# A change to a kernel

A Trainium2 kernel in raw Bass. Each change is traced through the code before it is run; then its result is given, and at the end why.

## The inputs

From the reference program:

~~~python
kernel_name = 'mk_metaformer_d4_conv_nchw256_r4_1cf09a'
~~~

The reference program's inputs, by name, type and shape:

~~~text
x: float32 [16, 64, 16, 16]
L0_conv_conv_up_w: float32 [32, 64, 3, 3]
L0_conv_conv_up_b: float32 [32]
L0_conv_centroids: float32 [32, 64]
L0_conv_upfc_w: float32 [64, 2048]
L0_conv_upfc_b: float32 [64]
L0_conv_t1_w: float32 [64, 128, 1, 1]
L0_conv_t1_b: float32 [64]
L0_conv_t2_w: float32 [64, 64, 1, 1]
L0_conv_t2_b: float32 [64]
L0_ffn_attention_mask: float32 [8, 1, 1, 1024]
L0_ffn_wr: float32 [64, 1]
L0_ffn_br: float32 [1]
L0_ffn_w1: float32 [64, 256]
L0_ffn_b1: float32 [256]
L0_ffn_w2: float32 [256, 64]
L0_ffn_b2: float32 [64]
L1_conv_w1: float32 [32, 64]
L1_conv_w2: float32 [64, 32]
L1_conv_w_enc: float32 [1, 64]
L1_conv_b_enc: float32 [1]
L1_ffn_gate_w: float32 [64, 16]
L1_ffn_gate_b: float32 [16]
L1_ffn_w1: float32 [16, 64, 128]
L1_ffn_w2: float32 [16, 64, 128]
L1_ffn_w3: float32 [16, 128, 64]
L2_conv_wq: float32 [128, 64]
L2_conv_wdw: float32 [64, 1, 3, 3]
L2_conv_wpw: float32 [256, 64]
L2_conv_wout: float32 [64, 128]
L2_conv_bout: float32 [64]
L2_ffn_Wr: float32 [64, 8]
L2_ffn_br: float32 [8]
L2_ffn_ln_g: float32 [8, 64]
L2_ffn_ln_b: float32 [8, 64]
L2_ffn_W1: float32 [8, 64, 256]
L2_ffn_b1: float32 [8, 256]
L2_ffn_W2: float32 [8, 256, 64]
L2_ffn_b2: float32 [8, 64]
L3_conv_w: float32 [64, 64, 3, 3]
L3_ffn_Wr: float32 [64, 8]
L3_ffn_br: float32 [8]
L3_ffn_W1: float32 [8, 64, 128]
L3_ffn_b1: float32 [8, 128]
L3_ffn_W2: float32 [8, 128, 64]
L3_ffn_b2: float32 [8, 64]
L3_ffn_gamma: float32 [64]
L3_ffn_beta: float32 [64]
~~~

## The kernel

This version passes the check below. Parts that the changes do not touch are left out, as marked.

~~~python
from contextlib import ExitStack, contextmanager
import concourse.bass as bass
from concourse import mybir
F32 = mybir.dt.float32
F32R = mybir.dt.float32r
I32 = mybir.dt.int32
ALU = mybir.AluOpType
ACT = mybir.ActivationFunctionType
X_AXIS = mybir.AxisListType.X
P = 128
B, C, H, W = 16, 64, 16, 16
PIX = H * W
TOK = B * PIX
NT = TOK // P
G = 4
TG = NT // G
# ... lines 17 to 19 left out
NCHUNK = TOK // CHUNK
# ... lines 21 to 26 left out
E2, H2 = 8, 256
# ... lines 28 to 30 left out
def build(nc, a, out):
    ctx = ExitStack()
    with ctx:
# ... lines 34 to 75 left out
        ps = ctx.enter_context(nc.psum_tensor("ps", [P, 8, 512], F32))
# ... lines 77 to 177 left out
        disp_dram = [nc.dram_tensor(f"disp_dram{ne}", [NCHUNK, ne, CHUNK], F32).ap() for ne in (E1, E2)]
# ... lines 179 to 190 left out
        route2 = [route(U[:, :, :], NT, E2)]
# ... lines 192 to 218 left out
        gw_6 = sb("gw_6", [P, E2])
        gw2_6 = sb("gw2_6", [P, 2, E2], F32R)
        b_gw_6 = sb("b_gw_6", [P, E2])
        lng_raw = sb("lng_raw", [E2, P])
        lnb_raw = sb("lnb_raw", [E2, C])
        lng = sb("lng", [P, E2])
        lnb = sb("lnb", [C, E2])
        b1_raw = sb("b1_raw", [2 * E2, P])
        b1_6 = sb("b1_6", [P, 2 * E2])
        b1_t = sb("b1_t", [P, 2 * E2])
        b2_6 = sb("b2_6", [P, E2 // 2])
        w1_raw = sb("w1_raw", [P, E2, H2], region="mid")
        w1_6 = sb("w1_6", [P, 2, E2, H2], F32R, region="mid")
        w1_whole = over("w1_whole", "w1_6", [P, 2, E2, H2])
        w2_6 = sb("w2_6", [P, E2, 2, C], region="late")
# ... lines 234 to 241 left out
        conv_copy = [sb(f"conv_copy{i}", [P, 2, PIX], region="last") for i in range(2)]
# ... lines 243 to 251 left out
        im = [sb(f"im{i}", [B, E3], region="last") for i in range(8)]
        i1 = [sb(f"i1_{i}", [B, 1], region="last") for i in range(4)]
# ... lines 254 to 265 left out
        w1_pick = [sb(f"w1_pick{i}", [P, 2, H3], region="last") for i in range(2)]
        w2_pick = [sb(f"w2_pick{i}", [P, C], region="last") for i in range(8)]
        gelu_buf = [hid_buf[i // 2][:, (i % 2) * PIX:(i % 2 + 1) * PIX] for i in range(8)]
        sum_copy = [sb(f"sum_copy{i}", [P, PIX], region="last") for i in range(2)]
# ... lines 270 to 303 left out
        def wwait(eng, key):
            eng.wait_ge(w_loaded[key][0], w_loaded[key][1])
# ... lines 306 to 322 left out
        def consts_pool(pool):
            plink(pool.memset(ident[:, :], 0.0))
            pool.affine_select(out=ident[:, :], in_=ident[:, :], compare_op=ALU.not_equal, fill=1.0, base=0,
# ... lines 326 to 334 left out
        s_cu, s_t, s_fc = [[sem(f"w_{part}_{step}") for step in ("ps", "copied")] for part in ("cu", "t", "fc")]
        def keep_clock(pe, bank, count, tile=None):
            tile = ones if tile is None else tile
            for _ in range(count):
                pe.matmul(ps[:, bank, 0:P], tile[:, :], tile[:, :], start=True, stop=True)
        def xt_tensor(pe):
            pe.wait_ge(s["ident"], 1)
            keep_clock(pe, 2, 5, ident)
# ... lines 343 to 352 left out
        def w0_tensor(pe):
            wwait(pe, "cu")
# ... lines 355 to 358 left out
            wwait(pe, "t1"); wwait(pe, "t2"); wwait(pe, "cent")
# ... lines 360 to 363 left out
            keep_clock(pe, 2, 11, ident)
        def fc_tensor(pe):
            wwait(pe, "fc")
# ... lines 367 to 421 left out
        def ln_norm(act, g, rstd_sem, u_sem, src=X, dst=None, by_dve=TG // 2):
            act.wait_ge(*rstd_sem(g + 1))
            for t in range(by_dve, TG):
                tt = g * TG + t
                last = act.activation(U[:, tt, :] if dst is None else dst[:, t, :], src[:, tt, :], ACT.Identity,
                                      bias=nmr[:, tt:tt + 1], scale=rstd[:, tt:tt + 1])
# ... lines 428 to 430 left out
        def chunk_stats(dve, i, src, ready, step):
# ... lines 432 to 437 left out
            elif step == 4:
# ... lines 439 to 451 left out
        def chunk_norm(act, i, rstd_sem, u_sem, src=X, dst=U):
            act.wait_ge(*rstd_sem(i + 1))
            for t in range(4):
                one = bass.ds(i * 4 + t, 1)
                last = act.activation(dst[:, one, :], src[:, one, :], ACT.Identity, bias=nmr[:, one], scale=rstd[:, one])
# ... lines 457 to 561 left out
        def c0_scalar(act):
            act.wait_ge(s["consts"], NCONST)
            wwait(act, "b_cu")
# ... lines 565 to 570 left out
                               ACT.Copy).then_inc(m["c0_xp"].sem, 1)
            def conv_out(g):
# ... lines 573 to 575 left out
                for r in range(2):
                    last = act.activation(convT[g % 2][:, r, :], ps[:, 2 + r, 0:PIX], ACT.Identity, bias=b_cu[:, :])
# ... lines 578 to 595 left out
        def c0_tensor(pe):
# ... lines 597 to 606 left out
            def conv(g):
                xp = padded_pair[g % 2][:, :, :].rearrange("p q (y x) -> p q y x", x=PADW)
                if g == 0:
                    keep_clock(pe, 2, 2, ident)
# ... lines 611 to 625 left out
            def logits_t(g):
# ... lines 627 to 630 left out
                keep_clock(pe, 6, 2, ident)
# ... lines 632 to 655 left out
            for g in range(G + 1):
# ... lines 657 to 660 left out
                if g == G:
                    keep_clock(pe, 1, 8)
                if g >= 1:
                    pool_up(g - 1)
                    if g == G - 1:
                        keep_clock(pe, 1, 3)
                    features(g - 1)
        def u_vector(dve):
# ... lines 669 to 701 left out
            wwait(dve, "b_fc")
# ... lines 703 to 705 left out
            wwait(dve, "b_t1")
# ... lines 707 to 716 left out
        def u_tensor(pe):
            pe.wait_ge(*m["c0_cv"](G))
            fc_tensor(pe)
            keep_clock(pe, 1, 4)
# ... lines 721 to 726 left out
            keep_clock(pe, 1, 3)
# ... lines 728 to 739 left out
            keep_clock(pe, 1, 4)
# ... lines 741 to 785 left out
        def t_scalar(act):
            act.wait_ge(*m["u_vd"](1))
            wwait(act, "b_t2")
            def first(g):
# ... lines 790 to 792 left out
                for r in range(2):
                    last = act.activation(mlp_hid[g % 2][:, r, :], ps[:, T_HID[g % 2][r], 0:PIX], ACT.Relu, bias=V[:, g, r:r + 1])
                last.then_inc(m["t_h"].sem, 1)
            def second(g):
# ... lines 797 to 799 left out
                for q in range(2):
                    last = act.activation(mlp_out[g % 2][:, q, :], ps[:, 4 + q, 0:PIX], ACT.Relu, bias=b_t2[:, :])
# ... lines 802 to 839 left out
        def ln_tensor(pe, fs_sem, ps_sem, ft_sem, first_wait=(), then=None, fill=None):
            for g in range(G):
                pe.wait_ge(*fs_sem(g + 1))
                if g >= 1:
                    pe.wait_ge(*ft_sem(2 * g))
                else:
                    for sem_, v in first_wait:
                        pe.wait_ge(*sem_(v))
                transpose_tiles(pe, tok_split[g % 2], (0, 1), ps_sem)
                if fill:
                    fill(pe, g)
                if g >= 1 and then:
                    then(g - 1)
            if then:
                pe.wait_ge(*ft_sem(2 * G))
                then(G - 1)
# ... lines 856 to 881 left out
        def f_vector(dve):
# ... lines 883 to 911 left out
            dve.sem_inc(m["v_last"].sem, 1)
        def f_weights(dve):
            wwait(dve, "wr0")
# ... lines 915 to 920 left out
        def f_scalar(act):
# ... lines 922 to 930 left out
            wwait(act, "f2")
            wwait(act, "b_f2")
            def gelu(u):
                for r in range(2):
# ... lines 935 to 937 left out
                    act.activation(ffn_hid[u % 4][:, r, :], ps[:, HID0[u % 2] + r, :], ACT.Gelu_apprx_tanh,
                                   bias=b_f1[:, u % 2:u % 2 + 1]).then_inc(m["f_h"].sem, 1)
            def move(g):
# ... lines 941 to 943 left out
                act.activation(ffn_outT[g % 2][:, :], ps[:, 4, :], ACT.Identity, bias=b_f2[:, :]).then_inc(m["f_y"].sem, 1)
# ... lines 945 to 954 left out
        def f_tensor(pe):
            def pairs(g):
                if g >= 2:
                    pe.wait_ge(*m["f_ft"](g - 1))
                elif g == 0:
                    pe.wait_ge(*m["x1"](G - 1))
                    keep_clock(pe, 0, 11)
                    pe.wait_ge(*m["x1"](G))
                    pe.wait_ge(*m["t_h"](G))
                if g >= 1:
                    keep_clock(pe, g % 2, 2)
# ... lines 966 to 984 left out
            wwait(pe, "f2")
            wwait(pe, "f1")
# ... lines 987 to 1040 left out
        def v_consts(dve):
# ... lines 1042 to 1050 left out
            wwait(dve, "wenc")
# ... lines 1052 to 1089 left out
        def v_scalar(act):
# ... lines 1091 to 1093 left out
            wwait(act, "wenc")
            act.activation(ba[0][:, :, :].rearrange("p b k -> p (b k)"), ps[0:C, 1, 0:C], ACT.Sigmoid,
                           bias=b_enc[:, :]).then_inc(m["v_a"].sem, 1)
# ... lines 1097 to 1099 left out
        def v_tensor(pe):
            wwait(pe, "l1w")
# ... lines 1102 to 1135 left out
        def router_tensor(pe, g, w2, ne, bank, done):
            for t in range(g * TG, (g + 1) * TG):
                at = t * 2 * ne
                last = pe.matmul(ps[:, bank + at // 512, at % 512:at % 512 + 2 * ne], tokT[:, t * P:(t + 1) * P],
                                 w2[:, :, :].rearrange("p h e -> p (h e)"), start=True, stop=True)
            last.then_inc(done.sem, 1)
# ... lines 1142 to 1147 left out
        def router_logits(dve, mm, rts, half, ne, bias, bank, rescale=None):
            rt, tiles = rts[half], NT // len(rts)
            r = [x[:, half * tiles:(half + 1) * tiles] for x in r8]
            dve.wait_ge(*mm["lg_ps"](G // len(rts) * (half + 1)))
# ... lines 1152 to 1156 left out
            vlink(dve.tensor_tensor(rt[0], rt[1], bcm(bias, tiles), ALU.add))
# ... lines 1158 to 1216 left out
        def add_weighed(pool, mm, pairs, between):
            pool.sem_inc(mm["acc"].sem, 1)
# ... lines 1219 to 1226 left out
        def weigh_wait(dve, mm, pairs, landed, i, p):
# ... lines 1228 to 1233 left out
            elif p <= 2:
# ... lines 1235 to 1241 left out
        e1 = signals((G, "var rstd fs xu"), (2, "dt_ps dt sub exp top"), (G, "lg_ps"), (NCHUNK, "ft_ps ft x"), (N1, "h_ps h2_ps"),
# ... lines 1243 to 1246 left out
        prep = signals((1, "filled moved bias_ps bias att"), (E2, "hi lo"))
# ... lines 1248 to 1258 left out
        def e1_weights_vector(dve):
            dve.wait_ge(s["consts"], NCONST)
            wwait(dve, "gw")
            vlink(dve.tensor_copy(gw2[:, 0, :], gw[:, :]))
            dve.tensor_tensor(gw2[:, 1, :], gw[:, :], gw2[:, 0, :].bitcast(F32), ALU.subtract).then_inc(s_gw, 1)
        def e1_weights_scalar(act, step):
            k, i = step // 4, step % 4
            if step == 0:
                wwait(act, "w12")
# ... lines 1268 to 1275 left out
        def e1_pool(pool):
            ln_pool(pool, 1e-5, e1["var"], e1["rstd"])
            hmask_pool(pool)
            for i in range(2):
                pool.memset(padded_img[i][:, :, :].bitcast(F32), 0.0).then_inc(m["d_edge"].sem, 1)
            def between(i, p):
                if i == 0 or (i == 1 and p == 1):
                    e = (PAIRS1 - 1) * i + p - 1
                    pool.wait_ge(*prep["hi"](e + 1))
                    pool.tensor_tensor(w1_6[:, 1, e, :], w1_whole[:, 1, e, :], w1_6[:, 0, e, :].bitcast(F32),
                                       ALU.subtract).then_inc(prep["lo"].sem, 1)
                if i >= 1 and p == 3:
                    chunk_rstd(pool, i - 1, eps_c, m["d_var"], m["d_rstd"])
            add_weighed(pool, e1, PAIRS1, between)
            chunk_rstd(pool, NCHUNK - 1, eps_c, m["d_var"], m["d_rstd"])
        def experts_back(pe, mm, pairs, i):
            pe.wait_ge(*mm["acc"](1 + (i + 1) * (pairs - 1)))
            pe.wait_ge(*mm["ta"](i + 1))
            for t in range(4):
                last = pe.transpose(ps[:, 7, t * P:(t + 1) * P], out_acc[:, t * P:(t + 1) * P], ident[:, :])
            last.then_inc(mm["t_ps"].sem, 1)
        def experts_sum(dve, mm, i):
            dve.wait_ge(*mm["t_ps"](i + 2))
            dve.tensor_reduce(out_sum[:, :, :], ps[:, 7, :].rearrange("p (t h c) -> p t c h", h=2, c=C), X_AXIS,
                              ALU.add).then_inc(mm["ta"].sem, 1)
        def experts_add(dve, mm, i):
            dve.wait_ge(*mm["ta"](i + 2))
            xs = X[:, bass.ts(i, 4), :]
            dve.tensor_tensor(xs, xs, out_sum[:, :, :], ALU.add).then_inc(mm["x"].sem, 1)
        def experts_finish(dve, mm, i):
            experts_sum(dve, mm, i)
            experts_add(dve, mm, i)
            dve.wait_ge(*mm["x"](i + 1))
        AT_WO, AT_B1 = 3 * INNER, 3 * INNER + C
        AT_LNG = AT_B1 + 2 * E2
        AT_LNB = AT_LNG + E2
        def prep_tensor(pe):
            wwait(pe, "datt")
            wwait(pe, "e2s")
            pe.transpose(ps[:, 6, AT_LNG:AT_LNG + E2], lng_raw[:, :], ident[0:E2, 0:E2])
            pe.transpose(ps[0:C, 6, AT_LNB:AT_LNB + E2], lnb_raw[:, :], ident[0:E2, 0:E2])
            pe.transpose(ps[0:C, 6, 0:INNER], wq_raw[:, :], ident[:, :])
            for k in range(2):
# ... lines 1319 to 1335 stand in the diff
            dve.wait_ge(s["ident"], 1)
            for h in range(2):
                hs = slice(h * C, (h + 1) * C)
                dve.tensor_copy(ident2[hs, :], ident[hs, hs])
            dve.tensor_copy(dw_hi[:, :], dw_raw[:, :])
            vlink(dve.tensor_copy(gw2_6[:, 0, :], gw_6[:, :]))
            dve.tensor_tensor(gw2_6[:, 1, :], gw_6[:, :], gw2_6[:, 0, :].bitcast(F32), ALU.subtract)
            vlink(dve.tensor_tensor(dw_lo[:, :], dw_raw[:, :], dw_hi[:, :].bitcast(F32), ALU.subtract))
        def place_tap(dve, t):
            dve.tensor_scalar(wdw[:, t, 0, :], ident2[:, :], dw_hi[:, t:t + 1].bitcast(F32), None, ALU.mult)
            dve.tensor_scalar(wdw[:, t, 1, :], ident2[:, :], dw_lo[:, t:t + 1], None, ALU.mult)
        def prep_vector(dve):
            dve.wait_ge(*prep["filled"](1))
            for h in range(2):
                hs = slice(h * C, (h + 1) * C)
                dve.tensor_copy(wq_t[hs, :], ps[0:C, 6, 0:INNER])
                dve.tensor_copy(wkv[hs, :, :].rearrange("p k i -> p (k i)"), ps[0:C, 6, INNER:3 * INNER])
            dve.tensor_copy(lng[:, :], ps[:, 6, AT_LNG:AT_LNG + E2])
            dve.tensor_copy(lnb[:, :], ps[0:C, 6, AT_LNB:AT_LNB + E2])
            dve.tensor_copy(b1_t[:, :], ps[:, 6, AT_B1:AT_B1 + 2 * E2])
            dve.tensor_copy(wo[:, :], ps[:, 6, AT_WO:AT_WO + C]).then_inc(prep["moved"].sem, 1)
            dve.wait_ge(*prep["moved"](1))
            vlink(dve.tensor_copy(wq[:, 0, :], wq_t[:, :]))
            dve.tensor_tensor(wq[:, 1, :], wq_t[:, :], wq[:, 0, :].bitcast(F32), ALU.subtract).then_inc(prep["att"].sem, 1)
        def prep_scalar(act, e):
            f = e // 2
            if e == 0:
                act.wait_ge(*prep["moved"](1))
                wwait(act, "e2w1")
            if e % 2 == 0:
                act.activation(w1_whole[:, 1, f, :], w1_raw[:, f, :], ACT.Copy, scale=lng[:, f:f + 1])
            else:
                act.activation(w1_6[:, 0, f, :], w1_raw[:, f, :], ACT.Copy, scale=lng[:, f:f + 1]).then_inc(prep["hi"].sem, 1)
        E1_BY_DVE = (0, 0, 0, TG // 2)
        def e1_front(dve, g):
            ln_norm_vector(dve, g, e1["rstd"], e1["xu"], by_dve=E1_BY_DVE[g])
            if g >= 2:
                dve.wait_ge(*e1["ft_ps"](2 * (g - 1)))
            split(dve, tok_split[g % 2], U[:, g * TG:(g + 1) * TG, :], e1["fs"])
        def e1_vector(dve):
# ... lines 1376 to 1378 left out
            dve.sem_inc(mm["m1"].sem, 2)
            dve.sem_inc(mm["w"].sem, 2)
            dve.sem_inc(mm["ta"].sem, 1)
# ... lines 1382 to 1396 left out
            def chunk(i, prev, taps=False):
                for e in range(E1):
# ... lines 1399 to 1408 left out
                    if taps:
                        if e == 3:
                            prep_taps(dve)
                        elif 4 <= e < 13:
                            place_tap(dve, e - 4)
                    if e % 4 == 3:
                        for p in (e // 2 - 3, e // 2 - 2):
                            if p >= 0:
                                weigh(i, p)
                            elif prev is not None:
# ... lines 1419 to 1431 left out
        def e1_scalar(act):
            mm = e1
            for g in range(G + 1):
                if g < G:
                    ln_norm(act, g, mm["rstd"], mm["xu"], by_dve=E1_BY_DVE[g])
                if g >= 1:
                    for j in (2 * g - 2, 2 * g - 1):
                        act.wait_ge(*mm["ft_ps"](j + 1))
                        act.activation(tokT[:, j * CHUNK:(j + 1) * CHUNK], ps[:, j % 2, :], ACT.Copy).then_inc(mm["ft"].sem, 1)
            act.sem_inc(mm["act"].sem, 2)
# ... lines 1442 to 1460 left out
        def e1_tensor(pe):
            mm = e1
            pe.wait_ge(s_gw, 1)
            def logits(g):
                if g == 0:
                    pe.wait_ge(*prep["moved"](1))
                if g == 2:
                    pe.wait_ge(*m["x3"](G))
                router_tensor(pe, g, gw2, E1, 6, mm["lg_ps"])
            def fill(pe, g):
                keep_clock(pe, 3, 8 if g == 0 else 3)
            pe.wait_ge(*m["x3"](2))
            keep_clock(pe, 3, 12)
            ln_tensor(pe, mm["fs"], mm["ft_ps"], mm["ft"], then=logits, fill=fill)
# ... lines 1475 to 1484 left out
            pe.sem_inc(mm["o_ps"].sem, 4)
            pe.sem_inc(mm["t_ps"].sem, 1)
            router_transpose(pe, mm, route1, 0, (5, 6))
            wwait(pe, "w3")
# ... lines 1489 to 1497 left out
            def chunk(i, prev):
                for e in range(E1):
# ... lines 1500 to 1505 left out
                    if e % 4 == 3:
                        if e >= 7:
                            outp(i, e // 4 - 1)
                        elif prev is not None:
# ... lines 1510 to 1517 left out
        sig5 = signals((G, "d_fs d_qe d_qn d_xo x5"), (3, "d_hm"), (2, "d_edge"), (1, "d_cw"),
                       (NCHUNK, "d_var d_rstd d_u d_ft_ps d_xp d_ql_ps d_ql d_qt_ps d_qt d_cv_ps d_kd d_k_ps d_km d_ke d_v_ps d_v d_kt_ps d_kt"),
# ... lines 1520 to 1528 left out
        def hmask_pool(pool):
# ... lines 1530 to 1532 left out
            pool.affine_select(out=hv, in_=hv, compare_op=ALU.is_ge, fill=0.0, base=0, pattern=[[-DH, HEADS], [0, DH]],
                               channel_multiplier=1).then_inc(m["d_hm"].sem, 1)
            pool.wait_ge(*m["d_hm"](2))
            pool.affine_select(out=hv, in_=hv, compare_op=ALU.is_ge, fill=0.0, base=DH - 1, pattern=[[DH, HEADS], [0, DH]],
                               channel_multiplier=-1).then_inc(m["d_hm"].sem, 1)
        ROUND = 1.5 * 2 ** 23
        def quantise(dve, step):
            if step == 0:
                wwait(dve, "cw")
# ... lines 1542 to 1628 left out
        def e2_front(dve, g):
            ln_norm_vector(dve, g, e2["rstd"], e2["xu"])
            if g >= 2:
                dve.wait_ge(*e2["ft_ps"](2 * (g - 1)))
            split(dve, tok_split[g % 2], U[:, g * TG:(g + 1) * TG, :], e2["fs"])
        def d_scalar(act):
# ... lines 1635 to 1656 left out
            def kexp(j):
# ... lines 1658 to 1660 left out
                act.activation(v_tok[j % 2][:, :, :].rearrange("p t c -> p (t c)"), ps[:, 6, :], ACT.Copy).then_inc(m["d_v"].sem, 1)
                act.wait_ge(*m["d_km"](j + 1))
                for r in range(2):
                    b = 2 * j + r
                    last = act.activation(k_exp[j % 2][:, r * PIX:(r + 1) * PIX], ps[:, 5, r * PIX:(r + 1) * PIX], ACT.Exp,
                                          bias=nkm[:, b:b + 1], accum_out=ksum[:, b:b + 1])
# ... lines 1667 to 1686 left out
            wwait(act, "datt")
# ... lines 1688 to 1694 left out
        def d_tensor(pe):
# ... lines 1696 to 1721 left out
            def kv(j):
                pe.wait_ge(*m["d_kd"](j + 1))
                if j >= 1:
                    pe.wait_ge(*m["d_ke"](j))
                    pe.wait_ge(*m["d_v"](j))
# ... lines 1727 to 1737 left out
            def ctxm(j):
                pe.wait_ge(*m["d_kt"](j + 1))
                pe.wait_ge(*m["d_v"](j + 1))
# ... lines 1741 to 1746 left out
            def qtr(g):
                if g == G - 1:
                    keep_clock(pe, 0, 8)
# ... lines 1750 to 1754 left out
            keep_clock(pe, 0, 14)
# ... lines 1756 to 1758 left out
            pe.wait_ge(*prep["att"](1))
# ... lines 1760 to 1799 left out
            for j in range(NCHUNK):
                if j + 1 < NCHUNK:
                    att(j + 1)
                if j == 0:
                    keep_clock(pe, 0, 3)
                proj(j)
        retire(e1)
        U2 = 2 * E2
        PAIRS2 = E2 // 2
        EXPERT2 = [t // 4 + PAIRS2 * (t % 4 // 2) for t in range(U2)]
        e2 = signals((G, "var rstd xu once fs"), (G, "lg_ps"), (1, "sub exp top dt_ps dt"), (NCHUNK, "ft_ps ft x"),
# ... lines 1811 to 1813 left out
        def e2_sync(sp):
# ... lines 1815 to 1817 left out
            wdma(sp, "e2s", b_gw_6[:, :], a["L2_ffn_br"].unsqueeze(0).to_broadcast([P, E2]))
# ... lines 1819 to 1823 left out
            for h in range(2):
                wdma(sp, "e2w1", w1_raw[h * C:(h + 1) * C, :, :], a["L2_ffn_W1"].rearrange("e d h -> d e h"))
# ... lines 1826 to 1834 left out
        def e2_pool(pool):
            wwait(pool, "datt")
# ... lines 1837 to 1846 left out
            for g in (2, 3):
                ln_twice_rstd(pool, g, 1e-5, e2["var"], e2["rstd"])
            for g in (1, 2, 3):
                ln_once_rstd(pool, g, 1e-5, e2["once"])
            def between(i, p):
                if i >= 1 and p == 1:
                    chunk_rstd(pool, i - 1, eps_c, m["q_var"], m["q_rstd"])
            add_weighed(pool, e2, PAIRS2, between)
            chunk_rstd(pool, NCHUNK - 1, eps_c, m["q_var"], m["q_rstd"])
        def taps_tensor(pe, u):
            wv = cw_q[:, :].rearrange("o (c t) -> o t c", t=9)
            if u == 1:
                pe.wait_ge(*m["d_cw"](1))
                for t in range(8):
                    last = pe.matmul(ps[0:C, 7, t * C:(t + 1) * C], wv[:, t, :], ident[0:C, 0:C], is_transpose=True)
                last.then_inc(m["q_wps"].sem, 1)
            if u == 9:
                pe.wait_ge(*m["q_tap"](1))
                pe.matmul(ps[0:C, 7, 0:C], wv[:, 8, :], ident[0:C, 0:C], is_transpose=True).then_inc(m["q_wps2"].sem, 1)
            if u == 15:
                pe.wait_ge(*m["q_w"](1))
        def taps_vector(dve, u):
            if u in (4, 6):
                h = (u - 4) // 2
                if h == 0:
                    dve.wait_ge(*m["q_wps"](1))
                last = dve.tensor_copy(cw_t[h * C:(h + 1) * C, 0:8, :], ps[0:C, 7, :].rearrange("p (t o) -> p t o", o=C))
                if h == 1:
                    last.then_inc(m["q_tap"].sem, 1)
            if u == 11:
                dve.wait_ge(*m["q_wps2"](1))
                dve.tensor_copy(cw_t[0:C, 8, :], ps[0:C, 7, 0:C])
                dve.tensor_copy(cw_t[C:P, 8, :], ps[0:C, 7, 0:C]).then_inc(m["q_w"].sem, 1)
        def e2_vector(dve):
            mm = e2
            dve.sem_inc(mm["w"].sem, 2)
            dve.sem_inc(mm["ta"].sem, 1)
            def rescale(dve, r1, r2):
                dve.wait_ge(*mm["once"](G))
# ... lines 1886 to 1895 stand in the diff
                weigh_wait(dve, mm, PAIRS2, s_landed[1], i, p)
                dve.scalar_tensor_tensor(out_acc[:, :] if p == 0 else weighed[p % 2], ps[:, 4 + p % 2, :], b2_6[:, p:p + 1],
                                         disp_all[:, p // 2, p % 2, :], ALU.add, ALU.mult).then_inc(mm["w"].sem, 1)
            def chunk(i, prev):
                for p in range(PAIRS2):
                    if prev is None:
                        for u in range(4 * p, 4 * p + 4):
                            taps_vector(dve, u)
                    if p >= 1:
                        weigh(i, p - 1)
                    elif prev is not None:
                        weigh(prev, PAIRS2 - 1)
                    if prev is None:
                        continue
                    if p == 1:
                        experts_finish(dve, mm, prev)
                        for step in range(STEPS):
                            chunk_stats(dve, prev, X, m["q_var"], step)
            chunk(0, None)
            with vchain.loop(1, NCHUNK, 3) as i:
                chunk(i, i - 1)
            weigh(NCHUNK - 1, PAIRS2 - 1)
            experts_finish(dve, mm, NCHUNK - 1)
            for step in range(STEPS):
                chunk_stats(dve, NCHUNK - 1, X, m["q_var"], step)
        def e2_scalar(act):
            mm = e2
            for g in range(G):
                for j in (2 * g, 2 * g + 1):
                    act.wait_ge(*mm["ft_ps"](j + 1))
# ... lines 1926 to 1934 stand in the diff
                    act.wait_ge(*mm["o_ps"](i * PAIRS2 + (u // 4 + 1)))
                    unit = 2 * EXPERT2[u] + u % 2
                    act.activation(hid_buf[u % 8][:, :], ps[:, u % 4, :], ACT.Gelu, bias=b1_6[:, unit:unit + 1]).then_inc(mm["act"].sem, 1)
                    if u == 7 and prev is None:
                        router_move(act, mm, 0, 6)
                    if u == 15 and prev is not None:
                        chunk_norm(act, prev, m["q_rstd"], m["q_u"])
            chunk(0, None)
            with act.Fori(1, NCHUNK) as i:
# ... lines 1944 to 1954 stand in the diff
                for part in range(2):
                    last = pe.matmul(ps[:, u % 4, :], w1_6[:, part, e, h * P:(h + 1) * P], tokT[:, bass.ts(i, CHUNK)],
                                     start=(part == 0), stop=(part == 1))
                last.then_inc(mm["h_ps"].sem, 1)
            pe.wait_ge(*prep["lo"](E2))
            pe.sem_inc(mm["o_ps"].sem, 2)
            pe.sem_inc(mm["t_ps"].sem, 1)
            def outp(i, p):
                pe.wait_ge(*mm["act"](i * U2 + (4 * p + 8)))
                pe.wait_ge(*mm["w"](i * PAIRS2 + (p + 1)))
                for h in range(2):
                    for r in range(2):
                        u = 4 * p + 2 * r + h
                        last = pe.matmul(ps[r * C:(r + 1) * C, 4 + p % 2, :], w2_6[:, EXPERT2[u], h, :], hid_buf[u % 8][:, :],
                                         start=(h == 0), stop=(h == 1))
                last.then_inc(mm["o_ps"].sem, 1)
# ... lines 1971 to 1977 stand in the diff
                        router_transpose(pe, mm, route2, 0, (6,))
                        wwait(pe, "e2w2")
                        taps_tensor(pe, 1)
                    if p >= 1:
                        outp(i, p - 1)
                    elif prev is not None:
                        outp(prev, PAIRS2 - 1)
                    if p >= 2 and prev is None:
                        taps_tensor(pe, (9, 15)[p - 2])
                    if p == 1 and prev is not None:
                        back(prev)
            def back(i):
                experts_back(pe, mm, PAIRS2, i)
            chunk(0, None)
            for i in range(1, NCHUNK):
                chunk(i, i - 1)
            outp(NCHUNK - 1, PAIRS2 - 1)
        retire(sig5)
        sig7 = signals((G, "q_ft_ps q_xp q_cv_ps q_cv q_t_ps x7"), (NCHUNK, "q_var q_rstd q_u"),
                       (2, "q_edge"), (1, "q_wps q_tap q_wps2 q_w"))
        m.update(sig7)
        def q_sync(sp):
            wdma(sp, "cw", cw_raw, a["L3_conv_w"].rearrange("o c h w -> o (c h w)"))
        def q_vector(dve):
            for g in range(G):
                xs = X[:, g * TG:(g + 1) * TG, :]
                dve.wait_ge(*m["q_t_ps"](g + 1))
                dve.tensor_tensor(xs, xs, ps[:, 6 + g % 2, :].rearrange("p (t c) -> p t c", c=C), ALU.add).then_inc(m["x7"].sem, 1)
                ln_stats_of(dve, g, m["x7"], m["i_var"])
        def q_scalar(act):
            def padded(g):
                act.wait_ge(*m["q_ft_ps"](g + 1))
                if g >= 2:
                    act.wait_ge(*m["q_cv_ps"](g - 1))
                dst = padded_pair[g % 2][:, :, :].rearrange("p q (y x) -> p q y x", x=PADW)
                act.activation(dst[:, :, 1:1 + H, 1:1 + W], ps[:, g % 2, :].rearrange("p (q y x) -> p q y x", q=2, x=W),
                               ACT.Copy).then_inc(m["q_xp"].sem, 1)
            def move(g):
                act.wait_ge(*m["q_cv_ps"](g + 1))
# ... lines 2017 to 2029 left out
        def q_tensor(pe):
            pe.wait_ge(*m["q_w"](1))
            def tr(g):
# ... lines 2033 to 2035 left out
                elif g == 0:
# ... lines 2037 to 2041 left out
            def conv(g):
# ... lines 2043 to 2046 left out
                elif g == 1:
# ... lines 2048 to 2056 left out
            def back(g):
# ... lines 2058 to 2060 left out
                elif g == 1:
# ... lines 2062 to 2079 left out
        retire(e2)
        NU = 2 * B
        sig8 = signals((G, "i_var i_rstd i_fs i_u i_xb z_var z_rstd z_u x8 i_ft_ps i_ft"),
                       (1, "i_sum i_mean i_lg_ps i_l i_e i_rw i_ld_ps i_l2 i_e2 i_w i_we i_top i_tr_ps i_tr i_bc_ps i_ready"),
                       (4 + NU, "i_h"), (8 + NU, "i_y_ps"), (NU, "i_h_ps i_ws i_ws2"), (2 + NCHUNK, "i_yc i_t_ps i_z"))
        m.update(sig8)
        CAP = -(-TOK * 5 // 4 // E3)
        def i_sync(sp):
            sp.wait_ge(*m["x5"](G))
            for h in range(2):
                wdma(sp, "i8", wr_8[h * C:(h + 1) * C, :], a["L3_ffn_Wr"])
            wdma(sp, "i8", br_8[:, :], a["L3_ffn_br"].unsqueeze(0).to_broadcast([B, E3]))
            wdma(sp, "i8", gam[:, :], a["L3_ffn_gamma"].unsqueeze(0).to_broadcast([P, C]))
            wdma(sp, "i8", bet[:, :], a["L3_ffn_beta"].unsqueeze(0).to_broadcast([P, C]))
            for h in range(2):
                wdma(sp, "i8", w1_8raw[h * C:(h + 1) * C, :, :], a["L3_ffn_W1"].rearrange("e d f -> d e f"))
            wdma(sp, "i8", w2_8[:, :, :], a["L3_ffn_W2"].rearrange("e f o -> f e o"))
            wdma(sp, "i8", b1_8[:, :], a["L3_ffn_b1"])
            wdma(sp, "i8", b2_8[:, :], a["L3_ffn_b2"])
        def i_pool(pool):
            ln_pool(pool, 1e-5, m["i_var"], m["i_rstd"])
            wwait(pool, "i8")
            for g in range(G):
                sl = slice(g * TG, (g + 1) * TG)
                pool.wait_ge(*m["i_fs"](g + 1))
                pool.wait_ge(*m["i_u"](g + 1))
                pool.tensor_tensor(X[:, sl, :], X[:, sl, :], bcm(bet[:, :], TG), ALU.add).then_inc(m["i_xb"].sem, 1)
            pool.wait_ge(*m["i_tr"](1))
            def picks(i):
                ids = pool.value_load(packed[0:1, i // 2:i // 2 + 1], min_val=0, max_val=E3 ** 8 - 1)
                for n in range(4 * (i % 2), 4 * (i % 2) + 4):
                    e = pool.snap((ids >> (3 * n)) & (E3 - 1), min_val=0, max_val=E3 - 1)
                    pool.wait_ge(*m["i_y_ps"](4 * i + 4))
                    u = 4 * i + n % 4
                    pool.tensor_tensor(w2_pick[n][:, :], w2_8[:, bass.ds(e, 1), :].rearrange("p e c -> p (e c)"),
                                       wsel[:, u:u + 1].to_broadcast([P, C]), ALU.mult).then_inc(m["i_ws2"].sem, 1)
            for i in range(NCHUNK):
                picks(i)
                if i in (4, 6):
                    ln_rstd(pool, (i - 4) // 2, 1e-5, m["z_var"], m["z_rstd"])
# ... lines 2120 to 2126 stand in the diff
            vlink(dve.memset(mean8[:, :], 0.0))
            for g in range(G):
                dve.wait_ge(*m["i_rstd"](g + 1))
                if not I_BY_DVE[g]:
                    dve.sem_inc(m["i_fs"].sem, 1)
                    continue
                for t in range(I_BY_DVE[g]):
                    tt = g * TG + t
                    last = dve.tensor_scalar(U[:, tt, :], X[:, tt, :], rstd[:, tt:tt + 1], nmr[:, tt:tt + 1], ALU.mult, ALU.add)
                last.then_inc(m["i_fs"].sem, 1)
            dve.wait_ge(*m["i_sum"](1))
            for r in range(2):
                last = dve.tensor_scalar(mean8[half(r), :].rearrange("p (q r) -> p r q", r=2)[:, r, :], ps[half(r), 3, C:C + B // 2],
                                         1.0 / PIX, None, ALU.mult)
            last.then_inc(m["i_mean"].sem, 1)
            dve.wait_ge(*m["i_lg_ps"](1))
            vlink(dve.tensor_tensor(im[0][:, :], ps[0:B, 3, 0:E3], br_8[:, :], ALU.add))
            vlink(dve.tensor_reduce(i1[0][:, :], im[0][:, :], X_AXIS, ALU.max))
            dve.tensor_scalar(im[1][:, :], im[0][:, :], i1[0][:, :], None, ALU.subtract).then_inc(m["i_l"].sem, 1)
            dve.wait_ge(*m["i_e"](1))
            vlink(dve.tensor_reduce(i1[0][:, :], im[2][:, :], X_AXIS, ALU.add))
            vlink(dve.reciprocal(i1[1][:, :], i1[0][:, :]))
            dve.tensor_scalar(im[3][:, :], im[2][:, :], i1[1][:, :], None, ALU.mult).then_inc(m["i_rw"].sem, 1)
            dve.wait_ge(*m["i_ld_ps"](1))
            vlink(dve.tensor_scalar(im[4][:, :], ps[0:B, 3, 0:E3], float(PIX), None, ALU.mult))
            vlink(dve.reciprocal(im[5][:, :], im[4][:, :]))
            vlink(dve.tensor_scalar(im[4][:, :], im[5][:, :], float(CAP), 1.0, ALU.mult, ALU.min))
            vlink(dve.tensor_tensor(im[0][:, :], im[3][:, :], im[4][:, :], ALU.mult))
            vlink(dve.tensor_reduce(i1[0][:, :], im[0][:, :], X_AXIS, ALU.max))
            dve.tensor_scalar(im[1][:, :], im[0][:, :], i1[0][:, :], None, ALU.subtract).then_inc(m["i_l2"].sem, 1)
            dve.wait_ge(*m["i_e2"](1))
            vlink(dve.tensor_reduce(i1[0][:, :], im[2][:, :], X_AXIS, ALU.add))
            vlink(dve.reciprocal(i1[1][:, :], i1[0][:, :]))
            vlink(dve.tensor_scalar(im[3][:, :], im[2][:, :], i1[1][:, :], None, ALU.mult))
            rv = rev[0:B, 0:E3]
            for k in range(2):
                prob = im[3] if k == 0 else im[6]
                vlink(dve.tensor_reduce(i1[2 + k][:, :], prob[:, :], X_AXIS, ALU.max))
                vlink(dve.tensor_scalar(im[4][:, :], prob[:, :], i1[2 + k][:, :], None, ALU.is_equal))
                vlink(dve.tensor_tensor(im[5][:, :], im[4][:, :], rv, ALU.mult))
# ... lines 2167 to 2193 left out
            dve.wait_ge(*m["i_ready"](1))
            dve.sem_inc(m["i_z"].sem, 2)
            def finish(i):
                dve.wait_ge(*m["i_t_ps"](i + 3))
                us_ = U[:, 4 * i:4 * i + 4, :]
                dve.tensor_tensor(us_, us_, ps[:, BACK[i % 2], 0:4 * C].rearrange("p (t c) -> p t c", c=C), ALU.add).then_inc(m["i_z"].sem, 1)
            def picks(i):
                ids = dve.value_load(packed[0:1, i // 2:i // 2 + 1], min_val=0, max_val=E3 ** 8 - 1)
                for k in range(2):
                    for r in range(2):
                        n = 4 * (i % 2) + 2 * r + k
                        e = dve.snap((ids >> (3 * n)) & (E3 - 1), min_val=0, max_val=E3 - 1)
                        if i >= 2:
                            dve.wait_ge(*m["i_h_ps"](4 * (i - 2) + 2 * k + r + 1))
                        dve.tensor_copy(w1_pick[i % 2][half(r), k, :],
                                        w1_8raw[half(r), bass.ds(e, 1), :].rearrange("p e f -> p (e f)")).then_inc(m["i_ws"].sem, 1)
            def zstats(g):
                dve.wait_ge(*m["i_z"](2 + 2 * g + 2))
                ln_stats(dve, g, U[:, g * TG:(g + 1) * TG, :], m["z_var"])
            def zout(g):
                sl = slice(g * TG, (g + 1) * TG)
                xc = tok_tmp[g % 2][:, :, :]
                ln_norm_vector(dve, g, m["z_rstd"], m["z_u"], src=U, dst=tok_tmp[g % 2], by_dve=Z_BY_DVE[g])
                vlink(dve.tensor_tensor(xc, xc, bcm(gam[:, :], TG), ALU.mult))
                dve.wait_ge(*m["i_xb"](g + 1))
                dve.tensor_tensor(X[:, sl, :], X[:, sl, :], xc, ALU.add).then_inc(m["x8"].sem, 1)
            for i in range(3):
                picks(i)
            for i in range(NCHUNK):
                if i + 3 < NCHUNK:
                    picks(i + 3)
                finish(i)
                if i % 2 == 1:
                    zstats(i // 2)
            for g in range(G):
                zout(g)
        def i_scalar(act):
            def pairs(g):
                act.wait_ge(*m["i_ft_ps"](g + 1))
# ... lines 2233 to 2240 stand in the diff
            act.wait_ge(*m["i_l2"](1))
            act.activation(im[2][:, :], im[1][:, :], ACT.Exp).then_inc(m["i_e2"].sem, 1)
            act.wait_ge(*m["i_w"](1))
            act.activation(i1[1][:, :], i1[0][:, :], ACT.Exp).then_inc(m["i_we"].sem, 1)
            act.wait_ge(*m["i_ready"](1))
            act.sem_inc(m["i_yc"].sem, 2)
            act.sem_inc(m["i_h"].sem, 4)
            def gelu(i):
                for n in range(4):
                    k, b = n // 2, 2 * i + n % 2
                    act.wait_ge(*m["i_h_ps"](4 * i + n + 1))
                    act.wait_ge(*m["i_y_ps"](4 * i + 4))
                    act.activation(gelu_buf[4 * (i % 2) + n], ps[:, HB[n], 0:PIX], ACT.Gelu,
                                   bias=b1u[:, k, b:b + 1]).then_inc(m["i_h"].sem, 1)
            def move(i):
                act.wait_ge(*m["i_y_ps"](4 * i + 12))
                act.wait_ge(*m["i_t_ps"](i + 1))
                act.activation(sum_copy[i % 2][:, :], ps[:, SUM[i % 2], 0:PIX], ACT.Identity,
                               bias=b2u[:, i:i + 1]).then_inc(m["i_yc"].sem, 1)
            def znorm_half(g, half):
                if half == 0:
                    act.wait_ge(*m["z_rstd"](g + 1))
                for t in range(4 * half, 4 * half + 4):
                    tt = g * TG + t
                    last = act.activation(tok_tmp[g % 2][:, t, :], U[:, tt, :], ACT.Identity, bias=nmr[:, tt:tt + 1], scale=rstd[:, tt:tt + 1])
                if half == 1:
                    last.then_inc(m["z_u"].sem, 1)
            gelu(0)
            for i in range(1, NCHUNK + 1):
                if i < NCHUNK:
                    gelu(i)
                move(i - 1)
                if i >= 5:
                    znorm_half((i - 5) // 2, (i - 5) % 2)
            for g in (2, 3):
                act.wait_ge(*m["x8"](g - 1))
# ... lines 2277 to 2284 stand in the diff
                    pe.wait_ge(*m["i_ft"](g - 1))
                elif g == 0:
                    pe.wait_ge(*m["q_xp"](G))
                for i in range(4):
                    last = pe.transpose(ps[:, g % 2, i * P:(i + 1) * P], pair(U, g * TG + 2 * i), ident[:, :])
                last.then_inc(m["i_ft_ps"].sem, 1)
                for i in range(4):
# ... lines 2292 to 2304 stand in the diff
            pe.transpose(ps[0:E3, 2, 2 * B:3 * B], im[7][:, :], ident[0:B, 0:B])
            pe.matmul(ps[:, 2, P:P + 4 * B], ones[0:B, :], dia[:, :, :, :].rearrange("p b k v -> p (b k v)"), start=True,
                      stop=True).then_inc(m["i_tr_ps"].sem, 1)
            pe.wait_ge(*m["i_tr"](1))
            pe.matmul(ps[:, 3, 0:2 * B], b1_8[:, :], hotT[:, :, :].rearrange("p k b -> p (k b)"), start=True, stop=True)
            dv = dwT[:, :].rearrange("p (q r) -> p r q", r=2)
            for r in range(2):
                last = pe.matmul(ps[r * C:(r + 1) * C, 3, 2 * B:2 * B + B // 2], b2_8[:, :], dv[:, r, :], start=True, stop=True)
            last.then_inc(m["i_bc_ps"].sem, 1)
            keep_clock(pe, 4, 4)
            pe.wait_ge(*m["i_ready"](1))
            pe.wait_ge(*m["i_ft"](G))
            pe.sem_inc(m["i_y_ps"].sem, 8)
            pe.sem_inc(m["i_t_ps"].sem, 2)
            def hidden(i):
                for n in range(4):
                    k, r = n // 2, n % 2
                    pe.wait_ge(*m["i_ws"](4 * i + n + 1))
                    pe.wait_ge(*m["i_h"](4 * i + n + 1))
                    pe.matmul(ps[:, HB[n], 0:PIX], w1_pick[i % 2][half(r), k, :], tokP[half(r), i * PIX:(i + 1) * PIX],
                              start=True, stop=True).then_inc(m["i_h_ps"].sem, 1)
            def outp(i):
                pe.wait_ge(*m["i_ws2"](4 * i + 4))
                pe.wait_ge(*m["i_yc"](i + 1))
                pe.wait_ge(*m["i_h"](4 * i + 8))
                for k in range(2):
                    for r in range(2):
                        first = 4 * (i % 2)
                        pe.matmul(ps[half(r), SUM[i % 2], 0:PIX], w2_pick[first + 2 * r + k][:, :], gelu_buf[first + 2 * k + r], start=(k == 0),
                                  stop=(k == 1)).then_inc(m["i_y_ps"].sem, 1)
            def back(i):
                pe.wait_ge(*m["i_yc"](i + 3))
                pe.wait_ge(*m["i_z"](i + 1))
                for h in range(2):
                    last = pe.transpose(ps[:, BACK[i % 2], h * P:(h + 1) * P], sum_copy[i % 2][:, h * P:(h + 1) * P], ident[:, :])
                last.then_inc(m["i_t_ps"].sem, 1)
            hidden(0)
            for i in range(NCHUNK):
                if i + 1 < NCHUNK:
# ... lines 2344 to 2371 left out
        def _(sp):
# ... lines 2373 to 2380 left out
            router_store(sp, e2, E2, range(0, 1), 0, s_stored[1])
            for i in range(NCHUNK):
                if i == 1:
                    router_store(sp, e2, E2, range(1, NCHUNK), 0, s_stored[1])
                router_load(sp, e2, E2, i, s_landed[1])
# ... lines 2386 to 2454 left out
~~~

## The check

Each version is built for the chip and then run in the instruction-level simulator with its race detector on. The run must end, and the outputs must be finite and agree with the reference within bounds. A version can fail by a data race, a semaphore race, a deadlock, NaN or inf, wrong values, a read of memory that it has not written, or a refusal by the build. The simulator fills memory that was never written with NaN and refuses most reads of bytes that still belong to an earlier tile.

## Change 1, to the kernel above

~~~diff
--- before.py
+++ after.py
@@ -1319,17 +1319,13 @@
                 pe.transpose(ps[0:C, 6, (1 + k) * INNER:(2 + k) * INNER], wkv_raw[:, k, :], ident[:, :])
             pe.transpose(ps[:, 6, AT_WO:AT_WO + C], wo_raw[:, :], ident[0:C, 0:C])
             pe.transpose(ps[:, 6, AT_B1:AT_B1 + 2 * E2], b1_raw[:, :], ident[0:2 * E2, 0:2 * E2]).then_inc(prep["filled"].sem, 1)
-        def bias_tensor(pe, g):
-            if g >= 2:
-                return
-            if g == 0:
-                wwait(pe, "e2w1")
-                pe.wait_ge(*m["d_v"](NCHUNK))
-            for u in range(g * E2, (g + 1) * E2):
+        def bias_tensor(pe):
+            wwait(pe, "e2w1")
+            pe.wait_ge(*m["d_v"](NCHUNK))
+            for u in range(2 * E2):
                 last = pe.matmul(ps[:, 6, u:u + 1], w1_raw[0:C, u // 2, (u % 2) * P:(u % 2 + 1) * P],
                                  lnb[:, u // 2:u // 2 + 1], start=True, stop=True)
-            if g == 1:
-                last.then_inc(prep["bias_ps"].sem, 1)
+            last.then_inc(prep["bias_ps"].sem, 1)
         def prep_taps(dve):
             wwait(dve, "datt")
             wwait(dve, "e2s")
@@ -1886,10 +1882,11 @@
                 vlink(dve.tensor_tensor(r8[6][:, :], vpe[:, :], rstd[:, :], ALU.mult))
                 vlink(dve.tensor_tensor(r8[7][:, :], r8[6][:, :], rn[:, :], ALU.mult))
                 vlink(dve.tensor_tensor(r1, r1, bc(r8[7][:, :], E2), ALU.mult))
-            dve.wait_ge(*prep["bias_ps"](1))
-            dve.tensor_tensor(b1_6[:, :], b1_t[:, :], ps[:, 6, 0:2 * E2], ALU.add).then_inc(prep["bias"].sem, 1)
             router_logits(dve, mm, route2, 0, E2, b_gw_6[:, :], 7, rescale)
             for step in range(TOP2_STEPS):
+                if step == 6:
+                    dve.wait_ge(*prep["bias_ps"](1))
+                    dve.tensor_tensor(b1_6[:, :], b1_t[:, :], ps[:, 6, 0:2 * E2], ALU.add).then_inc(prep["bias"].sem, 1)
                 router_top2(dve, mm, route2, 0, E2, step)
             wwait(dve, "e2b")
             def weigh(i, p):
@@ -1926,9 +1923,9 @@
                     act.activation(tokT[:, j * CHUNK:(j + 1) * CHUNK], ps[:, j % 2, :], ACT.Copy).then_inc(mm["ft"].sem, 1)
                 if g + 2 < G:
                     ln_norm(act, g + 2, mm["rstd"], mm["xu"])
-            act.wait_ge(*prep["bias"](1))
             act.sem_inc(mm["act"].sem, 4)
             router_scalar(act, mm, route2, 0)
+            act.wait_ge(*prep["bias"](1))
             def chunk(i, prev):
                 for u in range(U2):
                     act.wait_ge(*mm["h_ps"](i * U2 + (u + 1)))
@@ -1944,11 +1941,7 @@
                 chunk(i, i - 1)
         def e2_tensor(pe):
             mm = e2
-            def fill(pe, g):
-                bias_tensor(pe, g)
-                if g:
-                    keep_clock(pe, 2, 3)
-            ln_tensor(pe, mm["fs"], mm["ft_ps"], mm["ft"], then=lambda g: router_tensor(pe, g, gw2_6, E2, 7, mm["lg_ps"]), fill=fill)
+            ln_tensor(pe, mm["fs"], mm["ft_ps"], mm["ft"], then=lambda g: router_tensor(pe, g, gw2_6, E2, 7, mm["lg_ps"]))
             def hidden(i, u):
                 e, h = EXPERT2[u], u % 2
                 pe.wait_ge(*mm["act"](i * U2 + (u + 1)))
@@ -1971,7 +1964,8 @@
             def chunk(i, prev):
                 for p in range(PAIRS2):
                     if p == 1 and prev is None:
-                        keep_clock(pe, 5, 10)
+                        bias_tensor(pe)
+                        keep_clock(pe, 5, 4)
                     for u in range(4 * p, 4 * p + 4):
                         hidden(i, u)
                     if p == 1 and prev is None:
@@ -2120,7 +2114,7 @@
             for g in (2, 3):
                 ln_rstd(pool, g, 1e-5, m["z_var"], m["z_rstd"])
         Z_BY_DVE = (0, 0, TG // 2, TG // 2)
-        I_BY_DVE = (0, 0, TG // 2, TG // 2)
+        I_BY_DVE = (0, TG // 2, TG // 2, TG)
         HB, SUM, BACK = (2, 3, 4, 5), (6, 1), (7, 0)
         def i_vector(dve):
             wwait(dve, "i8")
@@ -2233,8 +2227,10 @@
                 act.activation(tokP[:, g * CHUNK:(g + 1) * CHUNK], ps[:, g % 2, :], ACT.Copy).then_inc(m["i_ft"].sem, 1)
             ln_norm(act, 0, m["i_rstd"], m["i_u"], by_dve=I_BY_DVE[0])
             for g in range(G):
-                if g + 1 < G:
+                if g + 1 < G - 1:
                     ln_norm(act, g + 1, m["i_rstd"], m["i_u"], by_dve=I_BY_DVE[g + 1])
+                elif g + 1 == G - 1:
+                    act.sem_inc(m["i_u"].sem, 1)
                 pairs(g)
             act.wait_ge(*m["i_l"](1))
             act.activation(im[2][:, :], im[1][:, :], ACT.Exp).then_inc(m["i_e"].sem, 1)
@@ -2277,8 +2273,9 @@
                 ln_norm(act, g, m["z_rstd"], m["z_u"], src=U, dst=tok_tmp[g % 2], by_dve=Z_BY_DVE[g])
         def i_tensor(pe):
             for g in range(G):
-                keep_clock(pe, 4, 3)
-                pe.wait_ge(*m["i_u"](g + 1))
+                keep_clock(pe, 4, 12 if g == 0 else 2)
+                if I_BY_DVE[g] < TG:
+                    pe.wait_ge(*m["i_u"](g + 1))
                 if I_BY_DVE[g]:
                     pe.wait_ge(*m["i_fs"](g + 1))
                 if g >= 2:
@@ -2292,13 +2289,12 @@
                     at = C + 2 * g + i // 2
                     last = pe.matmul(ps[:, 3, at:at + 1], pair(U, g * TG + 2 * i), ones[:, 0:1], start=(i % 2 == 0), stop=(i % 2 == 1))
             last.then_inc(m["i_sum"].sem, 1)
-            keep_clock(pe, 4, 3)
             pe.wait_ge(*m["i_mean"](1))
             wwait(pe, "i8")
             pe.matmul(ps[0:B, 3, 0:E3], mean8[:, :], wr_8[:, :], start=True, stop=True).then_inc(m["i_lg_ps"].sem, 1)
             pe.wait_ge(*m["i_rw"](1))
             pe.matmul(ps[0:B, 3, 0:E3], ones[0:B, 0:B], im[3][:, :], start=True, stop=True).then_inc(m["i_ld_ps"].sem, 1)
-            keep_clock(pe, 4, 20)
+            keep_clock(pe, 4, 10)
             pe.wait_ge(*m["i_top"](1))
             for k in range(2):
                 pe.transpose(ps[0:E3, 2, k * B:(k + 1) * B], hot[:, k, :], ident[0:B, 0:B])
~~~

### Trace

1. Hunks in order.
   - `bias_tensor`: loses its `g` argument and emits 16 matmuls (E2=8) into `ps[:, 6, 0:16]`, then one `bias_ps` increment.
   - `e2_vector`: the `bias_ps` wait and the `b1_6` add move from before `router_logits` to step 6 of the top-2 loop.
   - `e2_scalar`: the `prep["bias"]` wait moves after `act` += 4 and `router_scalar`.
   - `e2_tensor`: `fill` goes; `chunk(0, None)` at p=1 calls `bias_tensor`, then `keep_clock(pe, 5, 4)`.
   - `I_BY_DVE` becomes (0, 4, 4, 8), with TG = 32/4 = 8.
   - `i_scalar`: group 3's `ln_norm` is replaced by `act.sem_inc(m["i_u"].sem, 1)`.
   - `i_tensor`: filler counts change; the `i_u` wait is skipped where DVE owns all 8 tiles.

2. Operands of the moved bias matmuls. `w1_raw[0:C, ...]` is guarded by `wwait(pe, "e2w1")`. `lnb` is written by DVE in `prep_vector` ahead of the `prep["moved"]` increment, and PE waits on that in e1's `logits`. Bank 6 was last read by ACT for `v_tok`; `pe.wait_ge(*m["d_v"](NCHUNK))` covers that read. The output is fp32 in one bank, one column per matmul, each with its own start and no accumulation. These operands close.

3. Can the move make a cycle?
   - PE in `chunk(0, None)`, p=0: `hidden` u=0..3 waits for `act` 1..4, and `act.sem_inc(mm["act"].sem, 4)` now precedes `router_scalar` and the bias wait. PE therefore reaches p=1 without needing the bias.
   - PE issues the bias and increments `bias_ps`. DVE's step 6 then adds and increments `bias`; ACT enters its chunk and raises `act` to 5 at u=0.
   - PE's `hidden` u=4 needs 5, after the bias matmuls. `router_transpose` comes after `hidden` u=4..7.
   - The early four `act` credits do not expose banks 0 and 1: `ln_tensor` ends with `pe.wait_ge(*ft_sem(2 * G))`, so ACT's copies out of those banks are complete.
   
   No cycle appears. `TOP2_STEPS` is left out; a value of 6 or less would leave `bias` unset, and that cannot be decided here.

4. Could `router_transpose(..., (6,))` overwrite bank 6 while DVE reads it? ACT's gelu of u=0 waits on `prep["bias"](1)`, which the DVE add gives at completion. `hidden` u=4 waits for that gelu, and `router_transpose` follows u=7 on PE. Thus the DVE read is ordered before the transposes. `b1_6` is read only after the same wait. `keep_clock(pe, 5, 4)` uses bank 5 before the first `outp`, so no expert output is there. It closes on `hidden`'s `act` wait.

5. Does dropping `fill` lose a guard? It carried only the bias call and filler into bank 2. The PE waits on `e2w1` and `d_v` move with `bias_tensor`. No other wait goes.

6. `i_fs` by hand. DVE: g=0 does `dve.sem_inc`, count 1. At g=1, 4 tiles and `last.then_inc`, count 2; g=2 gives 3; g=3 normalises 8 tiles, count 4. The plain increment comes first and no tile work on this semaphore precedes it, so it cannot stand in for unfinished work. Of `i_u` and `i_fs`, PE at g=3 waits only `i_fs(4)`, and DVE wrote all of U tiles 24..31. Pool still waits both `i_fs(4)` and `i_u(4)`. This closes.

7. `i_u` by hand on ACT.
   - Before the loop: `ln_norm(0)`, 8 tiles, intended count 1.
   - g=0: `1 < 3`, `ln_norm(1)`, tiles 12..15, count 2; `pairs(0)`.
   - g=1: `2 < 3`, `ln_norm(2)`, tiles 20..23, count 3; `pairs(1)`.
   - g=2: `3 == G - 1`, `act.sem_inc(m["i_u"].sem, 1)`, count 4; `pairs(2)`.
   - g=3: only `pairs(3)`.
   
   The closing lines of `ln_norm` are left out; its `u_sem` argument and the PE waits imply one completion increment per call. The total agrees with pool's `i_u(4)`, so there is no starvation.

8. Is the plain increment ordered after `ln_norm(2)`'s? The wait at stake is PE at g=2: `I_BY_DVE[2]` is 4, so it executes `pe.wait_ge(*m["i_u"](3))` before transposing tiles 16..23. With `ln_norm(0)` and `ln_norm(1)` complete, the count is 2. The third unit should certify tiles 20..23. The Trainium skill's PSUM page separates engine instructions from sequencer-only ones, semaphore operations among the latter: the sequencer waits only for earlier instructions to be dispatched, so a trailing increment is not a completion signal.

9. Does something between the two hold the plain increment back? Between them stands `pairs(1)`: `act.wait_ge(*m["i_ft_ps"](2))` and a copy. `i_ft_ps(2)` comes from PE's transposes of group 1, which need `i_u(2)` and `i_fs(2)`, neither of which depends on group 2. If group 2's rstd is ready late in that interval, ACT can have dispatched tiles 20..23 and find `i_ft_ps(2)` already met. The `pairs(1)` copy is queued behind them, and nothing in `sem_inc` waits for either. So count 3 can be reached by {group 0, group 1, plain increment}.

10. Do the other waits rescue PE? At g=2 it also waits `i_fs(3)`, which certifies DVE's tiles 16..19 only, and `pe.wait_ge(*m["i_ft"](1))`, ACT's `pairs(0)` copy, issued before `ln_norm(2)`. Neither certifies tiles 20..23. In the earlier code the fourth increment came from an ACT activation in the strict FIFO behind group 2, so the count could not run ahead.

11. Remaining places. `keep_clock(pe, 4, 12 ...)` writes bank 4, which PE's filler already wrote at that point; the `HB` use of bank 4 comes later on PE. The reduced filler before `i_mean` and `i_top` removes no wait. DVE's newly owned group 1 and group 3 tiles wait `i_rstd(g+1)`, the same gate as ACT's writes.

12. The bias move holds: its riskiest access, DVE's bank 6 read against the transposes, closes on `hidden`'s `act` wait. The fault that stands is the plain `i_u` increment queued after a completion-signalled one, letting `i_u(3)` be met by the wrong increment. It is possible rather than certain, since ACT is often ahead of PE and the treatment of `sem_inc` behind in-flight activations decides whether it is reported. The forecast is a semaphore race, with considerable weight left on a pass.

Verdict before the run: it fails with a semaphore race (chance of passing: 46 in 100).

### Result

The version failed with a semaphore race.

~~~text
SemaphoreRace: Activation (I-2646) increments semaphore 130:c0_xp from 16 to 17 and is not ordered after PE (I-8769)'s wait for it >= 16, which can be met by Activation (I-2643) (incremented it to 16) and also by this update: on hardware the wait may pass after either.
~~~

## Trying a fix

Steps 8 and 9 found it. Semaphore 130:c0_xp likely now carries `i_u`: 16 is `i_u(3)`, met by I-2643, the last `ln_norm(2)` activation; I-2646 is `act.sem_inc`, raising 17 too early. It must follow `pairs(2)`'s wait, keeping `i_u(4)` for Pool.

~~~diff
--- before.py
+++ after.py
@@ -2230,5 +2230,5 @@
                 if g + 1 < G - 1:
                     ln_norm(act, g + 1, m["i_rstd"], m["i_u"], by_dve=I_BY_DVE[g + 1])
-                elif g + 1 == G - 1:
+                elif g == G - 1:
                     act.sem_inc(m["i_u"].sem, 1)
                 pairs(g)
~~~

At g=3 the increment follows `pairs(2)`'s wait for `i_ft_ps(3)`. PE gives that after its `i_u(3)` wait, which only `ln_norm(2)` can then meet, so Pool's `i_u(3)` is covered too. The total stays 4. PE skips `i_u(4)`, so no cycle forms; Pool's group 3 addition merely starts behind that wait. The remaining risk is a later fault hidden by this one, which leaves a pass likely. Chance of passing: 88 in 100.

The patched version passed the check.

The pass confirms that moving the plain increment to the g=3 trip ends the race; the patched version was not run on a chip. This cures the fault, since the increment now follows PE's group 2 transposes. DVE keeps all of group 3. Pool's `i_u(4)` wait now ends after `i_ft_ps(3)`. That `i_u` sits on the named semaphore rests on left-out lines.

## Why change 1 failed

An increment that could meet a wait in place of the one meant for it is safe when ordered after that wait, or after the increments that the wait counted. The message's own wording gives the first half. Before the change, the fourth unit came from an ACT activation queued in strict FIFO behind group 2's.

A chip could be harmed. The Trainium skill's PSUM page says a sequencer-only increment can fire while earlier engine work is in flight, so PE could transpose stale `U`. Not run on a chip.

The trace in hindsight. Steps 8 to 10 decided it. The gap between the two Activation ids, three instructions, agrees with the order that step 9 gives.

Step 7's one increment per `ln_norm` call rested on left-out lines; the counts in the message agree with it. Step 3 left `TOP2_STEPS` open; the patched version keeps the moved bias add and passes, so that doubt closes for the simulator. Step 12 doubted that the checker would report the race; it does. No second fault was named.

To carry over. When an engine's share of work shrinks to nothing and a plain `sem_inc` replaces its completion increment, check whether that increment can meet another engine's wait for the previous unit while the engine work behind that unit is still in flight.
